# A change to a kernel

A Trainium2 kernel in raw Bass. Each change is traced through the code before it is run; then its result is given, and at the end why.

## The inputs

From the reference program:

~~~python
kernel_name = 'mk_xattn_ffn_d4_seqx_r8_6f5333'
~~~

The reference program's inputs, by name, type and shape:

~~~text
x: float32 [64, 128, 128]
ctx_1024: float32 [64, 77, 128]
mask_BxS_ff1: float32 [64, 128]
mask_BxS2_ik0: int32 [64, 77]
mask_Bx1xSxS2_fk0: float32 [64, 1, 128, 77]
L0_xattn_Ws: float32 [128, 128]
L0_xattn_W: float32 [128, 128]
L0_xattn_w: float32 [128, 1]
L0_xattn_b: float32 [1, 128]
L0_xattn_Wcw: float32 [1, 128]
L0_xattn_bcw: float32 [1]
L0_xattn_Wcb: float32 [1, 128]
L0_xattn_bcb: float32 [1]
L0_ffn_gate_w: float32 [16, 128]
L0_ffn_w1: float32 [16, 128, 64]
L0_ffn_w3: float32 [16, 128, 64]
L0_ffn_w2: float32 [16, 64, 128]
L1_xattn_Wq: float32 [128, 128]
L1_xattn_bq: float32 [128]
L1_xattn_Wkv: float32 [128, 256]
L1_xattn_bkv: float32 [256]
L1_xattn_Wo: float32 [128, 128]
L1_xattn_bo: float32 [128]
L1_ffn_gate_w: float32 [8, 128]
L1_ffn_w1: float32 [8, 128, 128]
L1_ffn_b1: float32 [8, 128]
L1_ffn_w2: float32 [8, 128, 128]
L1_ffn_b2: float32 [8, 128]
L1_ffn_w3: float32 [8, 128, 128]
L1_ffn_b3: float32 [8, 128]
L1_ffn_sw1: float32 [256, 128]
L1_ffn_sw2: float32 [256, 128]
L1_ffn_sw3: float32 [128, 256]
L2_xattn_Wq: float32 [128, 128]
L2_xattn_bq: float32 [128]
L2_xattn_Wk: float32 [128, 128]
L2_xattn_bk: float32 [128]
L2_xattn_Wv: float32 [128, 128]
L2_xattn_bv: float32 [128]
L2_xattn_Wo: float32 [128, 128]
L2_xattn_bo: float32 [128]
L2_ffn_router_prob: float32 [4, 256, 4]
L2_ffn_norm_w: float32 [128]
L2_ffn_norm_b: float32 [128]
L2_ffn_q_w: float32 [128, 128]
L2_ffn_q_b: float32 [128]
L2_ffn_k_w: float32 [128, 128]
L2_ffn_k_b: float32 [128]
L2_ffn_v_w: float32 [128, 128]
L2_ffn_v_b: float32 [128]
L2_ffn_o_w: float32 [128, 128]
L2_ffn_o_b: float32 [128]
L3_xattn_Uq: float32 [128, 128]
L3_xattn_Vq: float32 [128, 128]
L3_xattn_bq: float32 [128]
L3_xattn_Uk: float32 [128, 128]
L3_xattn_Vk: float32 [128, 128]
L3_xattn_bk: float32 [128]
L3_xattn_Uv: float32 [128, 128]
L3_xattn_Vv: float32 [128, 128]
L3_xattn_bv: float32 [128]
L3_xattn_Uo: float32 [128, 128]
L3_xattn_Vo: float32 [128, 128]
L3_xattn_bo: float32 [128]
L3_ffn_router_w: float32 [128, 64]
L3_ffn_w1: float32 [64, 128, 128]
L3_ffn_w2: float32 [64, 64, 128]
~~~

## The kernel

This version passes the check below. Parts that the changes do not touch are left out, as marked.

~~~python
from contextlib import ExitStack
import concourse.bass as bass
from concourse import mybir
F32 = mybir.dt.float32
BF16 = mybir.dt.bfloat16
I32 = mybir.dt.int32
U32 = mybir.dt.uint32
ALU = mybir.AluOpType
ACT = mybir.ActivationFunctionType
AX = mybir.AxisListType.X
B = 64
S = 128
# ... lines 13 to 15 left out
FIRST = 24
# ... lines 17 to 20 left out
def real(i, n=B):
    return not isinstance(i, int) or 0 <= i < n
def past(i, back):
    return not isinstance(i, int) or i >= back
# ... lines 25 to 28 left out
def run_slots(eng, step, lead, tail, n=B, slots=2):
    first = 4
    last = first + (n - max(lead, 2) - first) // slots * slots
    for s in range(-lead, first):
        step(s, s % slots, s // 2)
    with eng.Fori(0, (last - first) // slots) as j:
        h = eng.snap(j * (slots // 2) + first // 2)
        s0 = eng.snap(2 * h)
        for v in range(slots):
            step(s0 + v, v, h + v // 2 if v > 1 else h)
    for s in range(last, n + tail):
        step(s, s % slots, s // 2)
# ... lines 41 to 45 left out
    def nth(self, name, i, back=0, n=B):
        if isinstance(i, int):
            i = min(i - back, n - 1) + back
        return i + (self.done[name] + 1 - back)
# ... lines 50 to 57 left out
def norm_vector(dve, m):
# ... lines 59 to 65 left out
    dve.tensor_scalar(m.MEAN[:, :], t[:, 0, :], 0.5, None, ALU.mult)
    dve.tensor_tensor(t[:, 3, :], t[:, 1, :], t[:, 1, :], ALU.mult).then_inc(m.s_norm_a, 1)
    dve.wait_ge(m.s_norm_a, 4 * k + 2)
    dve.tensor_scalar(t[:, 1, :], t[:, 3, :], 0.25, EPS, ALU.mult, ALU.add).then_inc(m.s_norm_a, 1)
    dve.wait_ge(m.s_norm_a, 4 * k + 3)
    dve.scalar_tensor_tensor(out=t[:, 0, :], in0=t[:, 2, :], scalar=1.0 / D, in1=t[:, 1, :],
                             op0=ALU.mult, op1=ALU.add).then_inc(m.s_norm_a, 1)
def norm_gpsimd(pool, m):
    pool.wait_ge(m.s_norm_a, 4 * m.norms + 4)
    pool.tensor_tensor(m.RSTD[:, 0:FIRST], m.norm_tmp[:, 0, 0:FIRST], m.MINUS_HALF[:, 0:FIRST], ALU.pow) \
        .then_inc(m.s_norm_b, 1)
def norm_gpsimd_rest(pool, m):
    pool.tensor_tensor(m.RSTD[:, FIRST:B], m.norm_tmp[:, 0, FIRST:B], m.MINUS_HALF[:, FIRST:B], ALU.pow) \
        .then_inc(m.s_norm_b, 1)
# ... lines 80 to 83 left out
def attention_layer(nc, m, k, w, heads, keys, scale, context=None, mask=None, topk=0, lowrank=False,
# ... lines 85 to 91 left out
    lag = 2 if topk else 1
    slots = 4
    k_ready = "k_by_scalar" if topk else "k"
    sfree = "copied" if topk else "sfree"
    less_max = "T" if mask is not None or topk else "sfree"
# ... lines 97 to 99 left out
    with ExitStack() as ctx:
        def sb(name, shape, dt=F32):
            return ctx.enter_context(nc.sbuf_tensor(f"a{k}_{name}", shape, dt))
# ... lines 103 to 113 left out
        kblk = sb("kblk", [D, 2, hpg * keys])
        vaug = sb("vaug", [keys, slots, heads * 32])
        mx = sb("mx", [S, 2, heads])
        T = sb("T", [S, 2, heads * keys])
        Pr = sb("Pr", [keys, 2, heads * S])
        oT = sb("oT", [D, 2, wide])
        rec = sb("rec", [S, 2, heads])
        O = sb("O", [S, 2, D])
        OT = sb("OT", [D, 2, S])
# ... lines 123 to 128 stand in the diff
            U = sb("U", [D, 4, D])
            V = sb("V", [D, 4, D])
        if inner is not None:
            nw = sb("nw", [D, 1])
            nb = sb("nb", [D, 1])
            y0 = sb("y0", [S, 2, D])
            in_stats = sb("in_stats", [S, 2, 6])
# ... lines 136 to 140 left out
        PS = m.PS
# ... lines 142 to 145 left out
        kT_ps = PS[:, 4, 128:128 + keys] if topk else PS[:, 7, 0:keys]
        v_ps = PS[0:keys, 7, 128:256]
        out_ps = PS[:, 7, 256:384]
        with nc.Block() as block:
            nload = [0]
            @block.sync
            def _(sp):
# ... lines 153 to 165 left out
                load(bk[:, :], w.bk.unsqueeze(1))
                load(bv[:, :], w.bv.partition_broadcast(D))
                load(bo[:, :], w.bo.partition_broadcast(D))
                if inner is not None:
                    load(nw[:, :], w.nw.unsqueeze(1))
                    load(nb[:, :], w.nb.unsqueeze(1))
            loaded = m.weight_loads + 16 * nload[0]
# ... lines 173 to 178 stand in the diff
                norm_vector(dve, m)
                dve.wait_ge(m.s_weights, loaded)
                dve.wait_ge(q["prep"], m.preps + 1)
                dve.memset(head_columns(vaug[:, :, :].rearrange("p u c -> p (u c)"), hps)[:, :, :, dh:dh + 1], 1.0)
                if inner is not None:
                    dve.tensor_tensor(bo[:, :], bo[:, :], m.WIDTH_TOKENS[:, :], ALU.mult)
                    dve.memset(Wcut[:, :, :], 0.0).then_inc(q["cut"], 1)
                    dve.wait_ge(q["cut"], 1)
                    for e in range(4):
                        dve.tensor_copy(Wcut[0:D >> e, e, 0:D >> e], Wo[0:D >> e, 0:D >> e])
                dve.tensor_scalar(bk_heads[:, :], m.HEAD[dh][:, :], bk[:, :], None, ALU.mult)
                dve.tensor_scalar(bqs[:, :], bq[:, :], scale, None, ALU.mult).then_inc(q["prep"], 1)
# ... lines 191 to 207 left out
        def _(sp):
            def step(i, v, h):
                u = v % 2
                if context is not None:
                    if past(i, 2):
                        sp.wait_ge(q["proj"], q.nth("proj", i, 2))
                    sp.dma_start(cT[:, u, :], context[:, bass.ds(i, 1), :].rearrange("p a c -> p (a c)")) \
                        .then_inc(q[f"ctx{u}"], 16)
                if mask is not None:
                    if past(i, 2):
                        sp.wait_ge(q["sfree1"], q.nth("sfree1", i, 2))
                    sp.dma_start(mk[:, u, :], mask[:, bass.ds(i, 1), :].rearrange("p a c -> p (a c)")) \
                        .then_inc(q[f"mask{u}"], 16)
            if context is not None:
                run_slots(sp, step, 0, 0, slots=slots)
        @block.tensor
        def _(pe):
            def scores(i, u):
# ... lines 226 to 230 left out
                for g in range(4):
                    last = pe.matmul(PS[:, g, 0:hpg * keys], qT[32 * g:32 * g + 32, u, :],
# ... lines 233 to 235 left out
            def turn_y(i, u):
                pe.wait_ge(q["y"], q.nth("y", i))
                last_turn = f"P{turns - 1}"
                if past(i, lag + 2):
                    pe.wait_ge(q[last_turn], q.nth(last_turn, i, lag + 2))
                pe.transpose(yT_ps, y[:, u, :], m.IDENT[:, :]).then_inc(q["yTps"], 1)
            def project_context(i, u, h):
                if context is not None:
                    pe.wait_ge(q[f"ctx{u}"], h * 16 + (16 + kv_base))
                    kv = cT
                else:
                    pe.wait_ge(q["xT"], q.nth("xT", i))
                    kv = yT
                if past(i, 1):
                    pe.wait_ge(q["v"], q.nth("v", i, 1))
                    if not topk:
                        pe.wait_ge(q[k_ready], q.nth(k_ready, i, 1))
                if past(i, lag + 3):
                    pe.wait_ge(q["x"], q.nth("x", i, lag + 3))
                if not topk:
                    pe.matmul(kT_ps, Wk[:, :], kv[:, u, :], start=True, stop=True)
                pe.matmul(v_ps, kv[:, u, :], Wv[:, :], start=True, stop=True).then_inc(q["projv"], 1)
            def project_query(i, u):
# ... lines 259 to 263 left out
                if past(i, lag + 1):
                    pe.wait_ge(q[freed], q.nth(freed, i, lag + 1))
# ... lines 266 to 268 left out
            def turn_scores(i, u, g):
                half = g // (turns // 2)
                if g in (0, turns // 2):
                    pe.wait_ge(q[f"{less_max}{half}"], q.nth(f"{less_max}{half}", i))
                if g >= 2:
                    pe.wait_ge(q[f"P{g - 2}"], q.nth(f"P{g - 2}", i))
                elif g == 0:
                    pe.wait_ge(q["q"], q.nth("q", i, -lag))
                    if topk:
                        pe.wait_ge(q[k_ready], q.nth(k_ready, i, -lag))
                else:
                    pe.wait_ge(q["yT"], q.nth("yT", i, -(lag + 1)))
                for j in range(4):
                    c = (4 * g + j) * keys
                    last = pe.transpose(PS[0:keys, 4 + g % 2, j * S:(j + 1) * S], T[:, u, c:c + keys],
# ... lines 284 to 301 left out
            def turn_back(i, u):
                pe.wait_ge(q["oT"], q.nth("oT", i))
                for g in range(2):
                    last = pe.transpose(PS[:, 6, g * S:(g + 1) * S], oT[:, u, g * S:(g + 1) * S],
                                        m.IDENT[:, :])
                last.then_inc(q["back"], 1)
# ... lines 308 to 310 left out
            def project_out(i, u):
                pe.wait_ge(q["OT"], q.nth("OT", i))
                if not topk:
                    pe.wait_ge(q[k_ready], q.nth(k_ready, i, -(lag + 2)))
                pe.wait_ge(q["v"], q.nth("v", i, -(lag + 2)))
                if inner is None:
                    last = pe.matmul(out_ps, OT[:, u, :], Wo[:, :], start=True, stop=True)
                else:
                    for e in range(4):
                        last = pe.matmul(PS[32 * e:32 * e + 32, 7, 256:384], OT[:, u, 32 * e:32 * e + 32],
                                         Wcut[:, e, :], start=True, stop=True, tile_position=(0, 32 * e))
                last.then_inc(q["out"], 1)
            def step(s, v, h):
                u, a = v % 2, (v + 1) % 2
                use, end, fin = s - lag, s - lag - 1, s - lag - 2
                if real(fin):
# ... lines 327 to 340 stand in the diff
                    turn_scores(use, (v - lag) % 2, 3)
# ... lines 342 to 348 stand in the diff
                    weigh_values(use, (v - lag) % 2, (v - lag) % slots)
            run_slots(pe, step, 1, lag + 2, slots=slots)
        @block.scalar
        def _(act):
            act.activation(m.scratch[:, 0:1], m.scratch[:, 1:2], ACT.Exp)
            def copy_pv(i, u):
                act.wait_ge(q["pv"], q.nth("pv", i))
# ... lines 356 to 361 stand in the diff
                    if past(i, 2):
                        act.wait_ge(q["xT"], q.nth("xT", i, 2))
                    act.activation(xw[:, u, :], yT_ps, ACT.Identity, bias=nb[:, :], scale=nw[:, :]) \
                        .then_inc(q["yT"], 1)
                else:
                    if past(i, 2):
                        act.wait_ge(q["proj"], q.nth("proj", i, 2))
                    act.activation(yT[:, u, :], yT_ps, ACT.Copy).then_inc(q["yT"], 1)
            def probabilities(i, u, g):
# ... lines 371 to 374 left out
                turned = PS[0:keys, 4 + g % 2, :]
                if topk:
                    act.activation(part, turned, ACT.Abs).then_inc(q[f"abs{g}"], 1)
                    act.wait_ge(q[f"abs{g}"], q.nth(f"abs{g}", i))
                    act.activation(part, part, ACT.Exp, scale=-1.0).then_inc(q[f"P{g}"], 1)
                else:
                    act.activation(part, turned, ACT.Exp).then_inc(q[f"P{g}"], 1)
            def copy_q(i, u):
# ... lines 383 to 385 left out
                act.activation(qT[:, u, :], qT_ps, ACT.Identity, bias=bqs[:, :], scale=scale) \
                    .then_inc(q["q"], 1)
            def spread_k(i, u):
                for j in range(hpg):
                    last = act.activation(kblk[:, u, j * keys:(j + 1) * keys], kT_ps, ACT.Identity,
                                          bias=bk_heads[:, j:j + 1], scale=m.HEAD[dh][:, j:j + 1])
                last.then_inc(q["k_by_scalar"], 1)
            def copy_scores(i, u, half):
                banks = slice(2 * half, 2 * half + 2)
                t4 = T[:, u, :].rearrange("p (g c) -> p g c", g=4)[:, banks, :]
                act.wait_ge(q["scores"], q.nth("scores", i))
                if past(i, 2):
                    turned = f"PT{turns // 2 * (half + 1) - 1}"
                    act.wait_ge(q[turned], q.nth(turned, i, 2))
                act.activation(t4, PS[:, banks, 0:hpg * keys], ACT.Copy).then_inc(q[f"copied{half}"], 1)
# ... lines 401 to 405 left out
            def step(s, v, h):
                a = (v + 1) % 2
                use, end = s - lag, s - lag - 1
                if real(end):
                    copy_pv(end, (v - lag - 1) % 2)
                if real(s + 1):
                    copy_yT(s + 1, a)
                if real(use):
# ... lines 414 to 419 stand in the diff
                        probabilities(use, (v - lag) % 2, 2)
                if topk and real(s):
                    copy_scores(s, v % 2, 1)
                if real(end):
                    copy_OT(end, (v - lag - 1) % 2)
                if real(use) and turns == 4:
                    probabilities(use, (v - lag) % 2, 3)
                if real(s + 1):
# ... lines 428 to 437 stand in the diff
                if inner is None:
                    pool.tensor_tensor(xi, xi, bo[:, :], ALU.add).then_inc(q["bias"], 1)
                else:
                    pool.tensor_tensor(y0[:, u, :], y0[:, u, :], bo[:, :], ALU.add).then_inc(q["y0"], 1)
                    pool.wait_ge(q["y0"], q.nth("y0", i))
                    pool.tensor_tensor(xi, xi, y0[:, u, :], ALU.add).then_inc(q["bias"], 1)
            def distances(i, u, half):
                t3 = T[:, u, :].rearrange("p (k h c) -> p k h c", k=2, c=keys)[:, half, :, :]
                m3 = mx[:, u, :].rearrange("p (k h) -> p k h", k=2)[:, half, :]
                pool.wait_ge(q[f"mx{half}"], q.nth(f"mx{half}", i))
                pool.tensor_tensor(t3, bcast(m3, 2, keys), t3, ALU.subtract).then_inc(q[f"distance{half}"], 1)
            def step(s, v, h):
                u, a = v % 2, (v + 1) % 2
                if inner is not None and real(s + 1):
# ... lines 452 to 454 left out
                    pool.tensor_tensor(yT[:, a, :], xw[:, a, :], m.WIDTH_FEATURES[:, :], ALU.mult) \
                        .then_inc(q["xT"], 1)
                if real(s):
                    if topk:
                        for half in range(2):
                            distances(s, u, half)
                    add_bias(s, u)
                if inner is not None and real(s + 2):
                    pool.wait_ge(q["ivar"], q.nth("ivar", s + 2))
                    pool.tensor_tensor(in_rstd[:, u, :], in_var[:, u, :], m.MINUS_HALF[:, 0:1], ALU.pow) \
                        .then_inc(q["irstd"], 1)
            run_slots(pool, step, 2, 0, slots=slots)
        @block.vector
        def _(dve):
            def pass_wait():
                dve.sem_inc(q["passed"], 1)
            def normalise(i, u):
                xi = m.X[:, bass.ds(i, 1), :].rearrange("p a d -> p (a d)")
                mean, rstd = m.MEAN[:, bass.ds(i, 1)], m.RSTD[:, bass.ds(i, 1)]
                if not isinstance(i, int):
                    dve.wait_ge(m.s_norm_b, 2 * m.norms + 2)
                if inner is None:
                    if past(i, 2):
                        dve.wait_ge(q["yTps"], q.nth("yTps", i, 2))
                    dve.tensor_scalar(y[:, u, :], xi, mean, rstd, ALU.subtract, ALU.mult).then_inc(q["y"], 1)
                    return
                if past(i, 2):
                    dve.wait_ge(q["bias"], q.nth("bias", i, 2))
                dve.tensor_scalar(y0[:, u, :], xi, mean, rstd, ALU.subtract, ALU.mult).then_inc(q["yraw"], 1)
                dve.wait_ge(q["yraw"], q.nth("yraw", i))
                dve.bn_stats(in_stats[:, u, :], y0[:, u, :]).then_inc(q["istat"], 1)
                dve.wait_ge(q["istat"], q.nth("istat", i))
                pass_wait()
                dve.bn_aggr(in_mv[:, u, :], in_stats[:, u, :]).then_inc(q["imv"], 1)
                dve.wait_ge(q["imv"], q.nth("imv", i))
                dve.tensor_scalar(in_var[:, u, :], in_mv[:, u, 1:2], EPS, None, ALU.add).then_inc(q["ivar"], 1)
            def normalise_inner(i, u):
                dve.wait_ge(q["irstd"], q.nth("irstd", i))
                if past(i, 2):
                    dve.wait_ge(q["yTps"], q.nth("yTps", i, 2))
                dve.tensor_scalar(y[:, u, :], y0[:, u, :], in_mv[:, u, 0:1], in_rstd[:, u, :],
                                  ALU.subtract, ALU.mult).then_inc(q["y"], 1)
            def norm_heads(i, u):
                pv = pv_ps.rearrange("p (h e) -> p h e", e=pitch)
                dve.wait_ge(q["back"], q.nth("back", i))
                dve.reciprocal(rec[:, u, :], pv[:, :, dh:dh + 1].rearrange("p h e -> p (h e)")) \
                    .then_inc(q["rec"], 1)
                dve.wait_ge(q["rec"], q.nth("rec", i))
                if past(i, 2):
                    dve.wait_ge(q["OTps"], q.nth("OTps", i, 2))
                dve.tensor_tensor(O[:, u, :].rearrange("p (h e) -> p h e", e=dh), pv[:, :, 0:dh],
                                  bcast(rec[:, u, :], 2, dh), ALU.mult).then_inc(q["O"], 1)
            def subtract_max(i, u, h, half):
                banks = slice(2 * half, 2 * half + 2)
                raw = PS[:, banks, 0:hpg * keys].rearrange("p g (a c) -> p g a c", c=keys)
                t4 = T[:, u, :].rearrange("p (g a c) -> p g a c", a=hpg, c=keys)[:, banks, :, :]
# ... lines 511 to 522 stand in the diff
                    dve.wait_ge(q[turned], q.nth(turned, i, 2))
                if mask is not None:
                    dve.wait_ge(q[f"mask{u}"], h * 16 + (16 + mask_base))
                    for g in range(2):
                        last = dve.scalar_tensor_tensor(
                            out=t4[:, g, :, :], in0=bcast(mk[:, u, :], 1, hpg), scalar=-1.0e9,
                            in1=raw[:, g, :, :], op0=ALU.mult, op1=ALU.add)
                    last.then_inc(q[f"sfree{half}"], 1)
                    dve.wait_ge(q[f"sfree{half}"], q.nth(f"sfree{half}", i))
                    dve.tensor_reduce(m3, t3, AX, ALU.max).then_inc(q[f"mx{half}"], 1)
                    dve.wait_ge(q[f"mx{half}"], q.nth(f"mx{half}", i))
                    dve.tensor_tensor(t3, t3, bcast(m3, 2, keys), ALU.subtract).then_inc(q[f"T{half}"], 1)
                    return
# ... lines 536 to 542 stand in the diff
                        half = h // (heads // 2)
                        dve.wait_ge(q[f"distance{half}"], q.nth(f"distance{half}", i))
# ... lines 545 to 563 stand in the diff
                dve.wait_ge(q["r2cut"], q.nth("r2cut", i))
                pass_wait()
                for h in range(heads):
                    last = dve.match_replace(t3[:, h, :], r2[:, u, 8 * h:8 * h + 8], t3[:, h, :], FAR)
                    if h == heads // 2 - 1:
                        last.then_inc(q["T0"], 1)
                last.then_inc(q["T1"], 1)
            def spread_k(i, u):
# ... lines 572 to 574 left out
                dve.scalar_tensor_tensor(
                    out=kblk[:, u, :].rearrange("p (a c) -> p a c", c=keys),
                    in0=bcast(kT_ps, 1, hpg), scalar=bk[:, :],
                    in1=bcast(m.HEAD[dh][:, :], 2, keys), op0=ALU.add, op1=ALU.mult).then_inc(q["k"], 1)
            def place_v(i, v):
                dve.wait_ge(q["projv"], q.nth("projv", i))
                if past(i, slots):
                    dve.wait_ge(q["pv"], q.nth("pv", i, slots))
                dve.tensor_tensor(head_columns(vaug[:, v, :], hps)[:, :, :, 0:dh],
                                  v_ps.rearrange("p (t a e) -> p t a e", a=hps, e=dh),
                                  bv[0:keys, :].rearrange("p (t a e) -> p t a e", a=hps, e=dh), ALU.add) \
                    .then_inc(q["v"], 1)
            def residual(i, u):
                xi = m.X[:, bass.ds(i, 1), :].rearrange("p a d -> p (a d)")
# ... lines 589 to 613 stand in the diff
                    normalise(s + 2, u)
                if real(s + 1):
                    place_v(s + 1, (v + 1) % slots)
                    if k_ready == "k":
                        spread_k(s + 1, a)
                if inner is not None and real(s + 2):
                    normalise_inner(s + 2, u)
            run_slots(dve, step, 2, lag + 2, slots=slots)
        used = ["y", "yTps", "yT", "proj", "projv", "q", k_ready, "v", "scores", f"{sfree}0", f"{sfree}1", "mx0", "mx1",
                "pv", "oT", "back", "rec", "O", "OTps", "OT", "out", "bias", "x"]
        used += [f"{n}{g}" for n in ("PT", "P") for g in range(turns)]
        used += ["distance0", "distance1"] if topk else []
        used += ["T0", "T1"] if less_max == "T" else []
        used += ["xT"] if inner is not None else []
        for n in used:
            q.done[n] += B
        if context is not None:
            m.ctx_loads += 16 * (B // 2)
        if mask is not None:
            m.mask_loads += 16 * (B // 2)
def seq(tensor, i):
    return tensor[:, bass.ds(i, 1), :].rearrange("p a d -> p (a d)")
def layer0_cross(nc, m, t):
# ... lines 637 to 642 left out
    with ExitStack() as ctx:
        def sb(name, shape, dt=F32):
            return ctx.enter_context(nc.sbuf_tensor(f"l0_{name}", shape, dt))
# ... lines 646 to 651 left out
        ctxT = sb("ctxT", [D, B, C])
# ... lines 653 to 674 left out
        PS = m.PS
# ... lines 676 to 711 left out
        def _(pe):
            def turn_y(i, u):
# ... lines 714 to 716 left out
                pe.transpose(yT_ps, y[:, u, :], m.IDENT[:, :]).then_inc(q["yTps"], 1)
# ... lines 718 to 767 left out
        def _(act):
# ... lines 769 to 774 left out
            def step(s, u, h):
# ... lines 776 to 784 left out
                if real(s + 2):
                    act.wait_ge(q["yTps"], q.nth("yTps", s + 2))
# ... lines 787 to 798 left out
                if real(s + 2):
# ... lines 800 to 804 left out
                    act.activation(text[:, u, :], text_ps, ACT.Identity, bias=bvec[:, :]).then_inc(q["text"], 1)
# ... lines 806 to 834 left out
        def _(dve):
# ... lines 836 to 845 left out
            def mask_rho(i, u):
# ... lines 847 to 855 left out
                dve.tensor_reduce(nmx[:, u, :], rho[:, u, :], AX, ALU.max, negate=True).then_inc(q["nmx"], 1)
            def attend(i, u):
# ... lines 858 to 870 left out
                dve.scalar_tensor_tensor(out=z[:, u, :], in0=acc[:, u, :], scalar=rec[:, u, :], in1=bc[:, :],
                                         op0=ALU.mult, op1=ALU.add).then_inc(q["z"], 1)
            def update(i, u):
                dve.tensor_scalar(y2[:, u, :], seq(m.X, i), m.MEAN[:, bass.ds(i, 1)], m.RSTD[:, bass.ds(i, 1)],
                                  ALU.subtract, ALU.mult).then_inc(q["y2"], 1)
                dve.wait_ge(q["y2"], q.nth("y2", i))
                dve.wait_ge(q["gate"], q.nth("gate", i))
                dve.scalar_tensor_tensor(out=y2[:, u, :], in0=y2[:, u, :], scalar=gate[:, u, 0:1], in1=seq(m.X, i),
                                         op0=ALU.mult, op1=ALU.add).then_inc(q["part"], 1)
                dve.wait_ge(q["part"], q.nth("part", i))
                dve.tensor_scalar(seq(m.X, i), y2[:, u, :], gate[:, u, 1:2], None, ALU.add).then_inc(q["x"], 1)
                dve.wait_ge(q["x"], q.nth("x", i))
                dve.bn_stats(seq(m.STATS, i), seq(m.X, i))
            def step(s, u, h):
# ... lines 885 to 897 left out
                if real(s + 3):
                    if past(s + 3, 2):
                        dve.wait_ge(q["yTps"], q.nth("yTps", s + 3, 2))
                    if not isinstance(s, int):
                        dve.wait_ge(m.s_norm_b, 2 * m.norms + 2)
                    dve.tensor_scalar(y[:, a, :], seq(m.X, s + 3), m.MEAN[:, bass.ds(s + 3, 1)],
                                      m.RSTD[:, bass.ds(s + 3, 1)], ALU.subtract, ALU.mult).then_inc(q["y"], 1)
            run_slots(dve, step, 3, 2)
G = 4
# ... lines 907 to 912 left out
def normalise_group(dve, m, q, y, i, u):
    if past(i, 2):
        dve.wait_ge(q["yTps"], q.nth("yTps", i, 2))
    if not isinstance(i, int) or i * G >= FIRST:
        dve.wait_ge(m.s_norm_b, 2 * m.norms + 2)
# ... lines 918 to 923 left out
    dve.tensor_tensor(y3, y3, rstd, ALU.mult).then_inc(q["y"], 1)
# ... lines 925 to 927 left out
def route_logits(dve, q, r, logits, E, i, u):
    dve.wait_ge(q["logits"], q.nth("logits", i))
    dve.tensor_reduce(r.mx[:, u, :], logits, AX, ALU.max).then_inc(q["lmax"], 1)
# ... lines 931 to 935 left out
def route_select(dve, q, r, E, K, normalise, i, u):
# ... lines 937 to 939 left out
    if not normalise:
        dve.tensor_reduce(r.sum[:, u, :], ex[:, :, 0:E], AX, ALU.add).then_inc(q["lsum"], 1)
# ... lines 942 to 952 left out
    dve.memset(r.top[:, u, :].rearrange("p (g e) -> p g e", e=8)[:, :, K:8], -1.0).then_inc(q["topk"], 1)
    dve.wait_ge(q["topk"], q.nth("topk", i))
# ... lines 955 to 958 left out
def route_weights(dve, q, r, E, normalise, with_mask, i, u):
# ... lines 960 to 963 left out
    rest = r.rest[:, u, :].rearrange("p (g e) -> p g e", e=E)
# ... lines 965 to 970 left out
    dve.scalar_tensor_tensor(out=sc, in0=out[:, :, 0:E], scalar=-1.5, in1=ex[:, :, 0:E], op0=ALU.is_lt,
                             op1=ALU.mult).then_inc(q["chosen"], 1)
    dve.wait_ge(q["chosen"], q.nth("chosen", i))
    if normalise:
        dve.tensor_reduce(r.sum[:, u, :], sc, AX, ALU.add).then_inc(q["lsum"], 1)
# ... lines 976 to 978 left out
        dve.tensor_tensor(sc, sc, bcast(r.rec[:, u, :], 2, E), ALU.mult).then_inc(q["prob"], 1)
# ... lines 980 to 982 left out
    dve.tensor_tensor(rest, sc, parts[:, :, 0:E], ALU.subtract).then_inc(q["rest1"], 1)
    dve.wait_ge(q["rest1"], q.nth("rest1", i))
    dve.tensor_copy(parts[:, :, E:2 * E], rest).then_inc(q["mid"], 1)
    dve.wait_ge(q["mid"], q.nth("mid", i))
    dve.tensor_tensor(rest, rest, parts[:, :, E:2 * E], ALU.subtract).then_inc(q["rest2"], 1)
    dve.wait_ge(q["rest2"], q.nth("rest2", i))
    dve.tensor_copy(parts[:, :, 2 * E:3 * E], rest).then_inc(q["parts"], 1)
# ... lines 990 to 994 left out
    r.mx, r.sum, r.rec = (sb(f"r_{name}", [S, 2, G]) for name in ("mx", "sum", "rec"))
    r.lt, r.sc, r.rest = (sb(f"r_{name}", [S, 2, G * E]) for name in ("lt", "sc", "rest"))
# ... lines 997 to 1001 left out
def front_tensor(pe, m, q, y, yT, gate, r, E):
    PS = m.PS
    def turn_y(i, u):
# ... lines 1005 to 1009 left out
        last.then_inc(q["yTps"], 1)
# ... lines 1011 to 1025 left out
def front_scalar(act, m, q, yT, r, E, reader):
    PS = m.PS
    def copy_y(i, u):
        act.wait_ge(q["yTps"], q.nth("yTps", i))
# ... lines 1030 to 1042 left out
def layer0_experts(nc, m, t):
    n = "L0_ffn_"
    E, K, NP = 16, 4, 8
    with ExitStack() as ctx:
        def sb(name, shape, dt=F32):
            return ctx.enter_context(nc.sbuf_tensor(f"e0_{name}", shape, dt))
# ... lines 1049 to 1058 left out
        PS = m.PS
# ... lines 1060 to 1153 left out
        def _(dve):
            def step(s, u, h):
                a = (u + 1) % 2
                for p in range(NP):
                    v = p % 2
                    if real(s, NG):
                        dve.wait_ge(q["silu"], nth_part(s, p, NP))
                        dve.tensor_tensor(gu[:, v, :], act_g[:, v, :], PS[:, 2 + v, :], ALU.mult).then_inc(q["gu"], 1)
# ... lines 1162 to 1164 left out
                        dve.tensor_tensor(hid[:, v, :], gu[:, v, :], PS[:, 4, :], ALU.mult).then_inc(q["hid"], 1)
# ... lines 1166 to 1183 left out
def layer1_experts(nc, m, t):
# ... lines 1185 to 1187 left out
    with ExitStack() as ctx:
        def sb(name, shape, dt=F32):
            return ctx.enter_context(nc.sbuf_tensor(f"e1_{name}", shape, dt))
# ... lines 1191 to 1211 left out
        PS = m.PS
# ... lines 1213 to 1332 left out
        def _(act):
            copy_y, exponential, copy_parts = front_scalar(act, m, q, yT, r, E, ("value", 2))
            def step(s, u, h):
                a = (u + 1) % 2
                for e in range(NE):
                    if real(s, NG):
# ... lines 1339 to 1343 left out
                        bias = {"bias": b1[:, e:e + 1]} if e < E else {}
                        act.activation(hid[:, e % 2, :], PS[:, 0, :], ACT.Silu, **bias).then_inc(q["hid"], 1)
# ... lines 1346 to 1374 left out
        def _(dve):
            def scale_x(i, u, e):
# ... lines 1377 to 1379 left out
                dve.tensor_tensor(xs[:, e % 2, :], yT[:, u, :], PS[:, 2, :], ALU.mult).then_inc(q["xs"], 1)
            def multiply(i, u, e):
                if e < E:
# ... lines 1383 to 1386 left out
                    dve.scalar_tensor_tensor(out=prod[:, e % 2, :], in0=PS[:, 3, :], scalar=b2[:, e:e + 1],
                                             in1=up[:, e % 2, :], op0=ALU.add, op1=ALU.mult).then_inc(q["prod"], 1)
# ... lines 1389 to 1428 left out
def layer3_experts(nc, m, t):
    n = "L3_ffn_"
    E, K, CAP, I = 64, 4, 128, 64
    SLOTS = E * CAP
    NP = E // 2
    with ExitStack() as ctx:
        def sb(name, shape, dt=F32):
            return ctx.enter_context(nc.sbuf_tensor(f"e3_{name}", shape, dt))
# ... lines 1437 to 1447 left out
        PS = m.PS
        with ExitStack() as inner:
# ... lines 1450 to 1457 left out
            lt, mx = sc("lt", [S, 2, G * E]), sc("mx", [S, 2, G])
# ... lines 1459 to 1491 left out
            with nc.Block() as block:
# ... lines 1493 to 1501 left out
                def _(pe):
                    def front(i, u):
# ... lines 1504 to 1508 left out
                        last.then_inc(q["yTps"], 1)
# ... lines 1510 to 1542 left out
                def _(act):
                    act.activation(m.scratch[:, 0:1], m.scratch[:, 1:2], ACT.Exp)
                    def step(s, u, h):
# ... lines 1546 to 1552 left out
                        if real(s + 1, NG):
                            act.wait_ge(q["yTps"], q.nth("yTps", s + 1))
# ... lines 1555 to 1576 left out
                def _(dve):
                    def normalise(i, u, h):
                        if not isinstance(i, int) or i >= 2:
                            dve.wait_ge(q[f"scat{u}"], h * (G * K * 16))
                        if not isinstance(i, int) or i * G >= FIRST:
                            dve.wait_ge(m.s_norm_b, 2 * m.norms + 2)
                        y3 = y[:, u, :].rearrange("p (g d) -> p g d", d=D)
                        dve.tensor_tensor(y3, group(m.X, i), bcast(m.MEAN[:, bass.ds(i * G, G)], 2, D),
                                          ALU.subtract).then_inc(q["centred"], 1)
                        dve.wait_ge(q["centred"], q.nth("centred", i))
                        dve.tensor_tensor(y3, y3, bcast(m.RSTD[:, bass.ds(i * G, G)], 2, D), ALU.mult) \
                            .then_inc(q["y"], 1)
                    def less_max(i, u):
                        lg = PS[:, 7, 0:G * E].rearrange("p (g e) -> p g e", e=E)
                        dve.wait_ge(q["logits"], q.nth("logits", i))
                        dve.tensor_reduce(mx[:, u, :], lg, AX, ALU.max).then_inc(q["lmax"], 1)
# ... lines 1593 to 1597 left out
                    def select(i, u):
# ... lines 1599 to 1601 left out
                        dve.tensor_reduce(lsum[:, u, :], ex3[:, :, 0:E], AX, ALU.add).then_inc(q["lsum"], 1)
# ... lines 1603 to 1613 left out
                        dve.memset(top[:, u, :].rearrange("p (g e) -> p g e", e=8)[:, :, K:8], -1.0) \
                            .then_inc(q["topk"], 1)
                        dve.wait_ge(q["topk"], q.nth("topk", i))
# ... lines 1617 to 1633 left out
                    def place(i, u):
# ... lines 1635 to 1640 left out
                        dve.tensor_scalar(far[:, u, :], PS[:, 5, 0:G * E], float(CAP), float(SLOTS), ALU.is_ge,
                                          ALU.mult).then_inc(q["far"], 1)
                        dve.wait_ge(q["near"], q.nth("near", i))
                        dve.tensor_tensor(key[:, u, :], near[:, u, :], mask_row, ALU.mult).then_inc(q["key"], 1)
# ... lines 1645 to 1647 left out
                        dve.tensor_tensor(skey[:, u, :], skey[:, u, :], mask_row, ALU.mult).then_inc(q["skey2"], 1)
# ... lines 1649 to 1681 left out
        with ExitStack() as inner:
# ... lines 1683 to 1695 left out
            def slots(table, i):
# ... lines 1697 to 1781 left out
            def _(dve):
                def step(s, u, h):
                    a = (u + 1) % 2
                    if real(s + 1, NP):
# ... lines 1786 to 1788 left out
                        dve.tensor_tensor(hid[:, a, :].rearrange("p (k c) -> p k c", c=I)[:, 0:4:3, :],
                                          gated[:, a, :].rearrange("p (e c) -> p e c", e=2),
                                          PS[:, 1 + a, 0:4 * I].rearrange("p (e c) -> p e c", e=2)[:, :, I:2 * I],
                                          ALU.mult).then_inc(q["hid"], 1)
# ... lines 1793 to 1798 left out
        with ExitStack() as inner:
# ... lines 1800 to 1817 left out
            def _(dve):
                def step(s, u, h):
                    a = (u + 1) % 2
                    if real(s + 1):
                        if not isinstance(s, int) or s + 1 >= 2:
# ... lines 1823 to 1827 left out
                    if not isinstance(s, int) or s >= 2:
                        dve.wait_ge(q[f"out{u}"], h * 16)
                    for k in range(K):
                        src = seq(m.X, s) if k == 0 else part[:, u, (k - 1) * D:k * D]
                        dve.scalar_tensor_tensor(out=part[:, u, k * D:(k + 1) * D], in0=yk[:, u, k * D:(k + 1) * D],
                                                 scalar=seq(weight, s)[:, k:k + 1], in1=src, op0=ALU.mult, op1=ALU.add) \
# ... lines 1834 to 1836 left out
                run_slots(dve, step, 1, 0)
            @block.sync
            def _(sp):
                def step(s, u, h):
                    sp.wait_ge(q["sum"], q.nth("sum", s))
                    sp.dma_start(t["out"][bass.ds(s, 1), :, :].rearrange("b s d -> (b s) d"),
                                 part[:, u, (K - 1) * D:K * D]).then_inc(q[f"out{u}"], 16)
                run_slots(sp, step, 0, 0)
                for u in range(2):
                    sp.wait_ge(q[f"out{u}"], B // 2 * 16)
def program(nc, t):
    with ExitStack() as ctx:
        def sb(name, shape, dt=F32):
            return ctx.enter_context(nc.sbuf_tensor(name, shape, dt))
# ... lines 1851 to 1853 left out
        m.X = sb("X", [S, B, D])
        m.STATS = sb("STATS", [S, B, 6])
        m.MEAN = sb("MEAN", [S, B])
        m.RSTD = sb("RSTD", [S, B])
        m.norm_tmp = sb("norm_tmp", [S, 4, B])
        m.MINUS_HALF = sb("MINUS_HALF", [S, B])
# ... lines 1860 to 1865 left out
        m.PS = ctx.enter_context(nc.psum_tensor("PS", [128, 8, BANK], F32))
        m.s_weights = sem("weights")
        m.s_norm_a = sem("norm_parts")
        m.s_norm_b = sem("norm_rstd")
        m.norms = m.weight_loads = m.ctx_loads = m.mask_loads = m.preps = 0
        m.at = Signals(ctx, nc, "at", [
            "prep", "fold", "ctx0", "ctx1", "mask0", "mask1",
            "y", "yTps", "yT", "proj", "projv", "q", "k", "k_by_scalar", "v", "scores", "sfree0", "sfree1",
# ... lines 1874 to 1880 stand in the diff
            layer(nc, m, t)
            m.norms += 1
def load_x(nc, m, t):
    with ExitStack() as ctx:
        parts = 8
        s_x = [ctx.enter_context(nc.semaphore(f"x_in{n}")) for n in range(parts)]
        s_const = ctx.enter_context(nc.semaphore("const_in"))
# ... lines 1888 to 1891 left out
        def _(sp):
            x = t["x"].rearrange("b s d -> s b d")
            for n in range(parts):
                c = slice(n * B // parts, (n + 1) * B // parts)
                sp.dma_start(m.X[:, c, :], x[:, c, :]).then_inc(s_x[n], 16)
# ... lines 1897 to 1904 left out
        def _(dve):
            dve.wait_ge(s_const, 16 * len(consts))
            dve.tensor_copy(m.IDENT_BF[:, :], m.IDENT[:, :])
            for b in range(B):
                if b % (B // parts) == 0:
                    dve.wait_ge(s_x[b // (B // parts)], 16)
                dve.bn_stats(m.STATS[:, b, :], m.X[:, b, :])
def layer1_cross(nc, m, t):
# ... lines 1913 to 1916 left out
    attention_layer(nc, m, 0, w, heads=16, keys=C, scale=8 ** -0.5, context=t["ctxT"])
def layer2_cross(nc, m, t):
    n = "L2_xattn_"
    w = Named()
    w.Wq, w.Wk, w.Wv, w.Wo = (t[n + f"W{c}T"] for c in "qkvo")
    w.bq, w.bk, w.bv, w.bo = (t[n + f"b{c}"] for c in "qkvo")
    attention_layer(nc, m, 1, w, heads=16, keys=C, scale=8 ** -0.5, context=t["ctxT"], mask=t["mask"])
def layer2_self(nc, m, t):
# ... lines 1925 to 1929 left out
    attention_layer(nc, m, 2, w, heads=8, keys=S, scale=D ** -0.5, inner=True)
def layer3_cross(nc, m, t):
    n = "L3_xattn_"
    w = Named()
    w.U, w.V = [t[n + f"U{c}T"] for c in "qkvo"], [t[n + f"V{c}T"] for c in "qkvo"]
    w.bq, w.bk, w.bv, w.bo = (t[n + f"b{c}"] for c in "qkvo")
    attention_layer(nc, m, 3, w, heads=16, keys=C, scale=8 ** -0.5, context=t["ctxT_reversed"], topk=64,
                    lowrank=True)
def laid_out(inputs):
# ... lines 1939 to 1970 left out
    half = 2 * pair[None, :, None] + (f // 64)[None, None, :]
# ... lines 1972 to 1994 left out
~~~

## The check

Each version is built for the chip and then run in the instruction-level simulator with its race detector on. The run must end, and the outputs must be finite and agree with the reference within bounds. A version can fail by a data race, a semaphore race, a deadlock, NaN or inf, wrong values, a read of memory that it has not written, or a refusal by the build. The simulator fills memory that was never written with NaN and refuses most reads of bytes that still belong to an earlier tile. The race detector takes semaphore waits and drains, with what follows from them, as order. Queue order serves between TensorE's matmuls and transposes, except in the row-tile case below; on another engine it does not order a compute instruction's write after an earlier compute instruction's read, whatever the distance. It also counts as data races, when nothing orders them, two engines on one PSUM bank and 32-partition quadrant, reads included; two matmuls from different row tiles of one tiling mode into one bank and quadrant; and two Pool instructions in which different Q7 cores both read or both write the same 16 partitions, the cores being counted from each operand's start partition. A wait on an engine's compute instruction covers its earlier compute instructions. Most reads of SBUF or PSUM bytes last written under another tensor's name are refused, padding included.

## Change 1, to the kernel above

~~~diff
--- before.py
+++ after.py
@@ -123,6 +123,7 @@
         if mask is not None:
             mk = sb("mk", [S, 2, C])
         if topk:
+            nmr = sb("nmr", [S, B])
             r1 = sb("r1", [S, 2, heads * 8])
             r2 = sb("r2", [S, 2, heads * 8])
         if lowrank:
@@ -173,6 +174,12 @@
             @block.gpsimd
             def _(pool):
                 norm_gpsimd(pool, m)
+                if topk:
+                    pool.wait_ge(m.s_norm_b, 2 * m.norms + 1)
+                    pool.tensor_tensor(nmr[:, 0:FIRST], m.MEAN[:, 0:FIRST], m.RSTD[:, 0:FIRST], ALU.mult) \
+                        .then_inc(q["mr"], 1)
+                    pool.wait_ge(q["mr"], 1)
+                    pool.tensor_scalar(nmr[:, 0:FIRST], nmr[:, 0:FIRST], -1.0, None, ALU.mult).then_inc(q["nmr"], 1)
             @block.vector
             def _(dve):
                 dve.memset(vaug[:, :, :], 0.0).then_inc(q["prep"], 1)
@@ -327,14 +334,16 @@
                     project_out(fin, (v - lag - 2) % 2)
                 if real(s):
                     scores(s, u)
+                if topk and real(end):
+                    turn_back(end, (v - lag - 1) % 2)
                 if real(s + 1):
                     turn_y(s + 1, a)
                 if real(use):
                     turn_scores(use, (v - lag) % 2, 0)
                     turn_scores(use, (v - lag) % 2, 1)
-                if real(s + 1) and context is not None:
+                if real(s + 1) and context is not None and not topk:
                     project_context(s + 1, a, h + (v + 1) // 2 - v // 2)
-                if real(end):
+                if not topk and real(end):
                     turn_back(end, (v - lag - 1) % 2)
                 if real(use) and turns == 4:
                     turn_scores(use, (v - lag) % 2, 2)
@@ -342,7 +351,9 @@
                 if real(end):
                     turn_out(end, (v - lag - 1) % 2)
                 if real(s + 1):
-                    if context is None:
+                    if topk:
+                        project_context(s + 1, a, h + (v + 1) // 2 - v // 2)
+                    elif context is None:
                         project_context(s + 1, a, 0)
                     project_query(s + 1, a)
                 if real(use):
@@ -356,6 +367,16 @@
                 if past(i, 2):
                     act.wait_ge(q["back"], q.nth("back", i, 2))
                 act.activation(oT[:, u, :], pv_ps, ACT.Copy).then_inc(q["oT"], 1)
+            def normalise(i, u):
+                xi = m.X[:, bass.ds(i, 1), :].rearrange("p a d -> p (a d)")
+                if not isinstance(i, int):
+                    act.wait_ge(q["nmr"], 2)
+                elif i < FIRST:
+                    act.wait_ge(q["nmr"], 1)
+                if past(i, 2):
+                    act.wait_ge(q["yTps"], q.nth("yTps", i, 2))
+                act.activation(y[:, u, :], xi, ACT.Identity, bias=nmr[:, bass.ds(i, 1)],
+                               scale=m.RSTD[:, bass.ds(i, 1)]).then_inc(q["y"], 1)
             def copy_yT(i, u):
                 act.wait_ge(q["yTps"], q.nth("yTps", i))
                 if inner is not None:
@@ -414,6 +435,8 @@
                     probabilities(use, (v - lag) % 2, 0)
                 if topk and real(s):
                     copy_scores(s, v % 2, 0)
+                if topk and real(s + 2):
+                    normalise(s + 2, v % 2)
                 if real(use):
                     probabilities(use, (v - lag) % 2, 1)
                     if turns == 4:
@@ -428,10 +451,16 @@
                     copy_q(s + 1, a)
                     if k_ready == "k_by_scalar":
                         spread_k(s + 1, a)
-            run_slots(act, step, 1, lag + 1, slots=slots)
+            run_slots(act, step, 2 if topk else 1, lag + 1, slots=slots)
         @block.gpsimd
         def _(pool):
             norm_gpsimd_rest(pool, m)
+            if topk:
+                pool.wait_ge(m.s_norm_b, 2 * m.norms + 2)
+                pool.tensor_tensor(nmr[:, FIRST:B], m.MEAN[:, FIRST:B], m.RSTD[:, FIRST:B], ALU.mult) \
+                    .then_inc(q["mr"], 1)
+                pool.wait_ge(q["mr"], 2)
+                pool.tensor_scalar(nmr[:, FIRST:B], nmr[:, FIRST:B], -1.0, None, ALU.mult).then_inc(q["nmr"], 1)
             def add_bias(i, u):
                 pool.wait_ge(q["y"], q.nth("y", i))
                 xi = m.X[:, bass.ds(i, 1), :].rearrange("p a d -> p (a d)")
@@ -511,12 +540,6 @@
                 t3 = T[:, u, :].rearrange("p (k h c) -> p k h c", k=2, c=keys)[:, half, :, :]
                 m4 = mx[:, u, :].rearrange("p (g a) -> p g a", a=hpg)[:, banks, :]
                 m3 = mx[:, u, :].rearrange("p (k h) -> p k h", k=2)[:, half, :]
-                if topk:
-                    dve.wait_ge(q[f"copied{half}"], q.nth(f"copied{half}", i))
-                    if past(i, 2):
-                        dve.wait_ge(q[f"distance{half}"], q.nth(f"distance{half}", i, 2))
-                    dve.tensor_reduce(m3, t3, AX, ALU.max).then_inc(q[f"mx{half}"], 1)
-                    return
                 dve.wait_ge(q["scores"], q.nth("scores", i))
                 if past(i, 2):
                     turned = f"PT{turns // 2 * (half + 1) - 1}"
@@ -536,7 +559,7 @@
                 dve.tensor_reduce(m4, raw, AX, ALU.max).then_inc(q[f"mx{half}"], 1)
                 dve.wait_ge(q[f"mx{half}"], q.nth(f"mx{half}", i))
                 dve.tensor_tensor(t4, raw, bcast(m4, 3, keys), ALU.subtract).then_inc(q[f"sfree{half}"], 1)
-            def drop_eight(i, u):
+            def select_eight(i, u):
                 t3 = T[:, u, :].rearrange("p (h c) -> p h c", c=keys)
                 for h in range(heads):
                     if h % (heads // 2) == 0:
@@ -545,19 +568,23 @@
                         pass_wait()
                     last = dve.max(r1[:, u, 8 * h:8 * h + 8], t3[:, h, :])
                 last.then_inc(q["r1"], 1)
+            def replace_eight(i, u):
+                t3 = T[:, u, :].rearrange("p (h c) -> p h c", c=keys)
                 dve.wait_ge(q["r1"], q.nth("r1", i))
                 pass_wait()
                 for h in range(heads):
                     last = dve.match_replace(t3[:, h, :], r1[:, u, 8 * h:8 * h + 8], t3[:, h, :], FAR)
                 last.then_inc(q["t1"], 1)
-            def drop_rest(i, u):
+            def select_rest(i, u):
                 t3 = T[:, u, :].rearrange("p (h c) -> p h c", c=keys)
-                rest = keys - topk - 8
                 dve.wait_ge(q["t1"], q.nth("t1", i))
                 pass_wait()
                 for h in range(heads):
                     last = dve.max(r2[:, u, 8 * h:8 * h + 8], t3[:, h, :])
                 last.then_inc(q["r2"], 1)
+            def replace_rest(i, u):
+                t3 = T[:, u, :].rearrange("p (h c) -> p h c", c=keys)
+                rest = keys - topk - 8
                 dve.wait_ge(q["r2"], q.nth("r2", i))
                 dve.memset(r2[:, u, :].rearrange("p (h e) -> p h e", e=8)[:, :, rest:8], FAR) \
                     .then_inc(q["r2cut"], 1)
@@ -589,25 +616,44 @@
                 dve.wait_ge(q["out"], q.nth("out", i))
                 dve.wait_ge(q["bias"], q.nth("bias", i))
                 dve.tensor_tensor(xi, out_ps, xi, ALU.add).then_inc(q["x"], 1)
+            def statistics(i):
+                xi = m.X[:, bass.ds(i, 1), :].rearrange("p a d -> p (a d)")
                 dve.wait_ge(q["x"], q.nth("x", i))
                 dve.bn_stats(m.STATS[:, bass.ds(i, 1), :].rearrange("p a d -> p (a d)"), xi)
             def step(s, v, h):
                 u, a = v % 2, (v + 1) % 2
                 end, fin = s - lag - 1, s - lag - 2
-                if topk and real(s - 1):
-                    drop_eight(s - 1, a)
+                if topk:
+                    if real(s - 1):
+                        select_eight(s - 1, a)
+                    if real(fin):
+                        residual(fin, (v - lag - 2) % 2)
+                    if real(s - 1):
+                        replace_eight(s - 1, a)
+                    if real(s):
+                        subtract_max(s, u, h, 0)
+                    if real(end):
+                        norm_heads(end, (v - lag - 1) % 2)
+                    if real(s + 1):
+                        place_v(s + 1, (v + 1) % slots)
+                    if real(s - 1):
+                        select_rest(s - 1, a)
+                    if real(fin):
+                        statistics(fin)
+                    if real(s):
+                        subtract_max(s, u, h, 1)
+                    if real(s - 1):
+                        replace_rest(s - 1, a)
+                    return
                 if real(fin):
                     residual(fin, (v - lag - 2) % 2)
-                if not topk and real(s):
+                    statistics(fin)
+                if real(s):
                     subtract_max(s, u, h, 0)
                 if real(end):
                     norm_heads(end, (v - lag - 1) % 2)
                 if real(s):
-                    if topk:
-                        subtract_max(s, u, h, 0)
                     subtract_max(s, u, h, 1)
-                if topk and real(s - 1):
-                    drop_rest(s - 1, a)
                 if inner is not None and real(s + 2):
                     normalise(s + 2, u)
                 if inner is None and real(s + 2):
@@ -1874,7 +1920,7 @@
             "copied0", "copied1", "distance0", "distance1", "mx0", "mx1", "pv", "oT", "back",
             "rec", "O", "OTps", "OT", "out", "bias", "x", "T0", "T1", "xT", "PT0", "PT1", "PT2", "PT3",
             "P0", "P1", "P2", "P3", "passed", "r1", "t1", "r2", "r2cut", "abs0", "abs1", "abs2", "abs3",
-            "y0", "yraw", "istat", "imv", "ivar", "irstd", "cut"])
+            "y0", "yraw", "istat", "imv", "ivar", "irstd", "cut", "mr", "nmr"])
         load_x(nc, m, t)
         for layer in (layer0_cross, layer0_experts, layer1_cross, layer1_experts, layer2_cross,
                       layer2_self, layer3_cross, layer3_experts):
~~~

### Trace

1. Hunks in order.
 - `nmr = sb("nmr", [S, B])` under `if topk`: 64 fp32, 256 bytes per partition.
 - First gpsimd block: after `norm_gpsimd`, a product `MEAN*RSTD` over columns 0:FIRST and a multiply by -1.0; semaphores `mr`, `nmr`.
 - PE step: for topk, `turn_back` moves ahead of `turn_y`, and `project_context` moves to after `turn_out`.
 - ACT: new `normalise` writes `y`, increments `y`, waits `nmr` and `yTps`; called at `s + 2` for topk, with `run_slots` lead 2.
 - Second gpsimd block: the same two instructions for columns FIRST:B.
 - DVE `subtract_max`: the `if topk:` branch is removed.
 - DVE: `drop_eight` and `drop_rest` are split into select and replace halves.
 - DVE: `statistics` is split out of `residual`, and the step is reordered with an early `return` for topk.
 - `Signals` gains `mr` and `nmr`.

2. Who is affected? Only `layer3_cross` passes `topk=64`; it has context, no mask and no inner. For the other layers the PE conditions reduce to the old order: `project_context` early with context, late without, and `turn_back` in its old place. On DVE, `residual` followed directly by `statistics` is the old body, and `subtract_max` 0, `norm_heads`, `subtract_max` 1 keep their order. Those layers run as before.

3. Is `nmr` written before it is read? The Pool waits for `s_norm_b` at `2*norms + 1`, which follows RSTD 0:24. MEAN is written by DVE before the last `s_norm_a` increment, the one that `norm_gpsimd` waited on. The product increments `mr` to 1, `wait_ge(q["mr"], 1)` follows, and the negation raises `nmr` to 1. The second block takes `mr` to 2 and `nmr` to 2. All operands are in SBUF from partition 0, so each Q7 core keeps its own 16 partitions. ACT `normalise(0)` to `normalise(5)` are integer trips with `i < 24` and wait for 1; the first loop trip is s = 4, i = 6, and it waits for 2. The tail trips from i = 60 up have no wait, but the loop on the same engine already waited for 2. Each read of `nmr` is therefore covered.

4. Is the moved `y` write ordered? `normalise(i)` waits for `yTps` of i - 2, so the PE has read that slot. With `bias = -mean*rstd` and `scale = rstd`, the ACTIVATE form `func(scale * in + bias)` gives the same quantity, with [S,1] operands. `add_bias` still waits for `y` before it alters X. At s = -2, ACT writes y(0), at s = -1 y(1); PE `turn_y(0)` at s = -1 finds y(0). This part holds together.

5. Can the PE reorder close a cycle? At step s, `turn_back(s-3)` needs `oT(s-3)`, from `copy_pv` at the head of the ACT step, which needs `pv` from the previous PE step. `project_context(s+1)` waits for `v(s)`, from the previous DVE step, and for `x(s-4)`, from `residual(fin)`, whose `out` was issued at the head of this PE step. DVE `place_v(s+1)` needs `projv(s+1)`, issued after `turn_out(s-3)`, and that needs `O` from `norm_heads`, which stands earlier on DVE. No cycle appears in the printed lines; the full wait lists of `turn_out` and `project_query` are left out.

6. The removed branch is the remaining place. For topk it held `wait_ge(copied{half})`, `wait_ge(distance{half}, back 2)`, a reduce of `t3` (SBUF T) into `m3`, and `return`. Does topk now have another path? The function goes on at `dve.wait_ge(q["scores"], ...)`. With `mask is None` it reaches:
 - `dve.tensor_reduce(m4, raw, AX, ALU.max).then_inc(q[f"mx{half}"], 1)`
 - `dve.tensor_tensor(t4, raw, bcast(m4, 3, keys), ALU.subtract).then_inc(q[f"sfree{half}"], 1)`
 Here `raw` is `PS[:, banks, 0:hpg * keys]`, and `t4` is T. The new topk step calls this with half 0 and half 1.

7. Trip s = 0, half 0. ACT `copy_scores(0, 0, 0)` is still called under `if topk and real(s)`. It waits for `scores(0)`, then reads PSUM banks 0 and 1 and writes T[:, 0] for those banks. DVE `subtract_max(0, 0, h, 0)` also waits only for `scores(0)` and reads banks 0 and 1, all 128 partitions. Does any wait place one after the other? ACT waits for no `mx` or `sfree` before the copy. DVE no longer waits for `copied0`; on this trip its other calls are `place_v` and the later half. The PT waits need `past(i, 2)` and are absent. So two engines touch one bank and quadrant unordered. The Trainium skill's page on PSUM says ScalarE and VectorE reads of one bank and quadrant collide even as reads against reads.

8. T suffers too. ACT's copy writes T for half 0 and DVE's subtract writes the same bytes, without a wait either way. The Pool's `distances` waits only for `mx0`, now raised by the PSUM reduce; that implies neither `copied0` nor the subtract on DVE, yet it reads and rewrites `t3`. Before the change `mx0` implied `copied0`. The three writers of T are unordered.

9. Middle trip s = 20: `subtract_max` adds a wait for `PT1(18)`, and ACT's copy waits for the same. Both are released together, so the pair stays unordered. Last trip s = 63 is the same. The values would also be wrong in many schedules (max minus a T already reduced by max), but that comes behind the race.

10. Does the split of the select and replace parts cure it? `select_eight(s-1)` waits for `distance0`, visible in the retained lines, which orders DVE after the Pool only, a step later. `replace_eight` waits `r1`, `select_rest` waits `t1`, `replace_rest` waits `r2`; `rest` moved along with its use. These waits are sound and do nothing for step 7. `statistics` keeps its wait for `x`.

11. Could the build refuse first? The fall-through takes one PSUM tensor operand on VectorE (`m4` is SBUF), which is legal. `nmr` is 256 bytes; the total cannot be formed from the printed lines. The increments of `sfree0/1` are unread in topk and harmless.

12. Weighing: the unordered ACT and DVE reads of banks 0 and 1 at s = 0 of layer 3 hold on every schedule, with the T writes behind them. Wrong values rank after. The forecast is a data race, reported before the outputs are compared.

Verdict before the run: it fails with a data race (chance of passing: 3 in 100).

### Result

The version failed with a data race.

~~~text
PsumBankConflict: PSUM bank conflict (core 0): Activation READ(PS) and the earlier DVE READ(PS) both use PSUM bank 0, partitions 0-31, and nothing orders them: the earlier instruction is DVE instruction #5175 and engine Activation is only synchronized with DVE instructions through #5173.
Prior Instruction I-14302 : DVE TensorReduce wait:S[at_scores]>=193 out=[dt.float32@a3_mx_set:[[32, 128], [1, 8]]] in=[dt.float32@PS_set:[[4096, 128], [512, 2], [77, 4], [1, 77]]] op=AluOpType.max axis=AxisListType.X  update:S[at_mx0]++1
Current Instruction I-13563 : ACT Activation wait:S[at_scores]>=193 out=[dt.float32@a3_T_set:[[2464, 128], [1, 616]]] in=[dt.float32@PS_set:[[4096, 128], [512, 2], [1, 308]], 0, 1, 0] func=ActivationFunctionType.Copy  update:S[at_copied0]++1
~~~

## Trying a fix

Step 7 found this fault. DVE #5175, writing `a3_mx_set`, is the fallen-through PSUM reduce; Activation's `at_copied0` instruction is `copy_scores`. Both wait only for `at_scores` >= 193, or 3*64 + 1, trip 0. Restoring the deleted branch makes DVE read copied T in both halves.

~~~diff
--- before.py
+++ after.py
@@ -541,4 +541,10 @@
                 m4 = mx[:, u, :].rearrange("p (g a) -> p g a", a=hpg)[:, banks, :]
                 m3 = mx[:, u, :].rearrange("p (k h) -> p k h", k=2)[:, half, :]
+                if topk:
+                    dve.wait_ge(q[f"copied{half}"], q.nth(f"copied{half}", i))
+                    if past(i, 2):
+                        dve.wait_ge(q[f"distance{half}"], q.nth(f"distance{half}", i, 2))
+                    dve.tensor_reduce(m3, t3, AX, ALU.max).then_inc(q[f"mx{half}"], 1)
+                    return
                 dve.wait_ge(q["scores"], q.nth("scores", i))
                 if past(i, 2):
~~~

The top-k reduce reads only T after `copied0` or `copied1`, so DVE leaves banks 0 to 3 and `mx` again orders the Pool after the copy. ACT issues both copies before anything that needs the later DVE work, so no printed cycle appears. The run already reached layer 3, so `nmr` fits. The remaining risk is a conflict hidden by the first one, in the moved `turn_back` or `project_context`, whose PSUM neighbours are partly left out. Chance of passing: 84 in 100.

The patched version passed the check.

The run confirms that the restored branch clears the bank conflict and that nothing hidden behind it fails the check; it was not run on a chip. The patch cures the fault and adds back only the order that the top-k path had before the change. It gives up only the removal of that branch: `nmr`, the ACT `normalise`, the PE order and the split DVE phases stay. No other printed place needs the same repair.

## Why change 1 failed

The check's own rule decides: two engines on one PSUM bank and 32-partition quadrant need an order between them, reads included. Before the change, `copied{half}` put the DVE reduce after ACT's copy, the reduce took `t3` from SBUF, and `return` kept top-k out of the PSUM code. The same wait made `mx{half}` imply `copied{half}` for the Pool's `distances`.

A chip could be harmed if the two reads overlap in time: the Trainium skill's page on PSUM measured overlapping ScalarE and VectorE reads of one bank and quadrant as raising the collision error, mostly with wrong data. This kernel on a chip: not run.

The trace in hindsight. The forecast was right. Step 7 decided it: both engines read banks 0 and 1 after `scores(0)` with nothing between, as the message shows for bank 0.

Step 3 is false in "The tail trips from i = 60 up have no wait". In `run_slots`, `last` is 4 + (64 - 2 - 4) // 4 * 4 = 60, so the tail starts at s = 60 and `normalise` gets i = 62 and 63; the loop covers i = 6 to 61. The conclusion there, that the loop's wait for 2 covers the tail, stands.

The conflict over T in step 8 is absent from the patched version. The pass also settles, for the checker, the new `nmr`, `y` and PE order of steps 3 to 5, where step 5 had left `turn_out` and `project_query` to unprinted lines.

To carry over. When a change removes an early-return branch for one mode, follow that mode into the code below: list the waits lost and check whether the fall-through uses a PSUM bank and quadrant that another engine also uses for that mode, reads included, or bytes that another engine writes, with no order between the two.
